# A change to a kernel

A Trainium2 kernel in raw Bass. Each change is traced through the code before it is run; then its result is given, and at the end why.

## The inputs

From the reference program:

~~~python
kernel_name = 'mk_conv_attn_hybrid_d2_conv_nchw256_r2_dcbaa4'
~~~

The reference program's inputs, by name, type and shape:

~~~text
x: float32 [4, 128, 32, 32]
L0_conv_Wq: float32 [16, 128]
L0_conv_bq: float32 [16]
L0_conv_Wk: float32 [16, 128]
L0_conv_bk: float32 [16]
L0_conv_Wv: float32 [128, 128]
L0_conv_bv: float32 [128]
L0_conv_gamma: float32 [1]
L1_attn_qkv_w: float32 [128, 2048]
L1_attn_qkv_b: float32 [2048]
L1_attn_lunchbox: float32 [128, 32]
L1_attn_proj_w: float32 [1024, 128]
L1_attn_proj_b: float32 [128]
L1_ffn_router_w: float32 [8, 128]
L1_ffn_w1: float32 [8, 341, 128]
L1_ffn_w2: float32 [8, 128, 341]
L1_ffn_w3: float32 [8, 341, 128]
~~~

## The kernel

This version passes the check below. Parts that the changes do not touch are left out, as marked.

~~~python
from contextlib import ExitStack
import concourse.bass as bass
from concourse import mybir
ALU = mybir.AluOpType
ACT = mybir.ActivationFunctionType
AX_X = mybir.AxisListType.X
F32 = mybir.dt.float32
F32R = mybir.dt.float32r
BF16 = mybir.dt.bfloat16
I32 = mybir.dt.int32
P = 128
C_IDENT = 0
# ... lines 13 to 16 left out
FFN_MAX = 72
# ... lines 18 to 22 left out
class Uses:
    def __init__(self, filled, drained, order):
        self.filled, self.drained = filled, drained
        self.at = {use: n for n, use in enumerate(order)}
        assert len(self.at) == len(order)
    def before(self, i, use, n=0):
        return self.at[use, i, n] + 1
    def after(self, i, use, n=0):
# ... lines 31 to 33 left out
def conv_attn_moe_kernel(nc, x, cst, tri, tokid, pad_ids, wqk, bqk, wvT, bvB, gammaB, wq, bq, lunch, wvD, bvD, wp, bpB,
                         routerT, w13, w2T, out):
    IMAGES, C, N = x.shape
    TILES = N // P
    TOKENS = IMAGES * N
    DQK = 16
    STACK = 4 * DQK
    HEADS = wp.shape[1]
    EXPERTS = routerT.shape[1]
    HID2 = w13.shape[2]
    HID = HID2 // 2
    CHUNK = -(-HID // 3)
    REGION = TOKENS + P
    EARLY_TILES = -(-(2 * (IMAGES - 1) * N - EXPERTS * (P - 1)) // P)
    FFN_TILES = 2 * TOKENS // P + EXPERTS - 1
    LATE_TILES = FFN_TILES - EARLY_TILES
# ... lines 50 to 52 left out
    HALVES = 2 * IMAGES
    SLOTS8 = 8
    EARLY_WORDS, LATE_WORDS = -(-EARLY_TILES // SLOTS8), -(-LATE_TILES // SLOTS8)
    H13 = 170
    W_A = HID2 // 2 + 1
    HALF = N // 2
# ... lines 59 to 62 left out
    y_dram = nc.dram_tensor("y_dram", [RESULTS, C], F32, kind="Internal").ap()
    with ExitStack() as ctx:
# ... lines 65 to 68 left out
        def sem(name):
            return ctx.enter_context(nc.semaphore(name))
# ... lines 71 to 80 left out
        wv_hi = sb("wv_hi", [P, HEADS * C], F32R)
# ... lines 82 to 95 left out
        qk_hi = sb("qk_hi", [P, N], F32R)
# ... lines 97 to 100 left out
        xt = sb("xt", [P, TILES, C])
# ... lines 102 to 113 left out
        ln1 = sb("ln1", [P, TILES, C])
        lnT = sb("lnT", [P, N])
        lnT_hi = sb("lnT_hi", [P, N], F32R)
        lnT_lo = sb("lnT_lo", [P, N], F32R)
# ... lines 118 to 129 left out
        t2 = sb("t2", [P, IMAGES * TILES, C])
        wp_raw = t2[:, (IMAGES - 1) * TILES:IMAGES * TILES, :]
# ... lines 132 to 149 left out
        gates = sb("gates", [P, 2, IMAGES * TILES])
        base = sb("base", [P, EXPERTS])
        tok = sb("tok", [P, 2 * TILES], I32)
        slots = sb("slots", [P, IMAGES, 2 * TILES], I32)
        counts = sb("counts", [1, EXPERTS])
        counts_i = sb("counts_i", [1, EXPERTS], I32)
        n_tiles, left = sb("n_tiles", [1, EXPERTS]), sb("left", [1, EXPERTS])
        some_ends, more_ends, ends = (sb(name, [1, EXPERTS]) for name in ("some_ends", "more_ends", "ends"))
        taken = sb("taken", [1, EXPERTS])
        offset, jump = sb("offset", [1, EXPERTS + 1]), sb("jump", [1, EXPERTS])
        past = sb("past", [1, EARLY_WORDS * SLOTS8, EXPERTS])
        expert_f, row_f = sb("expert_f", [1, EARLY_WORDS * SLOTS8]), sb("row_f", [1, EARLY_WORDS * SLOTS8])
        word_f = sb("word_f", [1, EARLY_WORDS])
# ... lines 163 to 168 stand in the diff
            assert used[0] <= TILES * N
            return spare[:, used[0] - cols:used[0]]
        w13_hi = place(W13).bitcast(F32R)
        x_rows = [place(XW) for _ in range(SLOTS8)]
        y_rows = [place(C) for _ in range(SLOTS8)]
# ... lines 174 to 180 stand in the diff
        bank_s = [psum(f"bank_s{h}", [P, N]) for h in range(2)]
        bank_c = [psum(f"bank_c{h}", [P, 512]) for h in range(2)]
        loaded = {n: sem(f"{n}_loaded") for n in ("cst", "wqk", "wv", "attn", "router", "w2", "tok")}
        x_loaded, w13_loaded, w13_parts = sem("x_loaded"), sem("w13_loaded"), sem("w13_parts")
        consts_made, pool_made = sem("consts_made"), sem("pool_made")
        K = TILES // 2
        def order_a(h):
            def next_image(i):
                return [("qk", i, 0), ("xt", i, 0), ("v", i, 0)] + [("scores", i, n) for n in range(TILES)] + [("rows", i, 0)]
            order, last = next_image(0), IMAGES - 1
            for i in range(IMAGES):
                if i > 0:
                    order += [("turned", i - 1, 1)] * (h == 1) + [("ln2", i - 1, h)] + [("route", i - 1, 0)] * (h == 0)
                if i < last:
                    order += next_image(i + 1)
# ... lines 196 to 199 left out
        def order_s(b):
            order = [("scores", 0, m) for m in range(K)]
            for i in range(IMAGES):
                order += [("rank", i - 1, 0)] * (i > 0 and b == 0) + [("vh", i, k) for k in range(HEADS // 2)]
                if i + 1 < IMAGES:
                    order += [("scores", i + 1, m) for m in range(K)]
            return order
        def order_c(b):
            return [use for i in range(IMAGES) for use in [("pv", i, k) for k in range(K)]
                    + [("ln1", i, 0), ("qsum" if b == 0 else "bias", i, 0), ("attn", i, 0)]]
        A = [Uses(sem(f"a_filled{h}"), sem(f"a_drained{h}"), order_a(h)) for h in range(2)]
        S = [Uses(sem(f"s_filled{b}"), sem(f"s_drained{b}"), order_s(b)) for b in range(2)]
        Cb = [Uses(sem(f"c_filled{b}"), sem(f"c_drained{b}"), order_c(b)) for b in range(2)]
        def routing(i, h):
            return (A[0], bank_a[0]) if i == IMAGES - 1 else (A[h], bank_a[h])
        def ranking(i):
            return (A[0], bank_a[0]) if i == IMAGES - 1 else (S[0], bank_s[0])
        stack_step, max_step = sem("stack_step"), sem("max_step")
        norm_step, gate_step = sem("norm_step"), sem("gate_step")
        rstd_ready, exp_ready = sem("rstd_ready"), sem("exp_ready")
        ids_added, ln2_copied = sem("ids_added"), sem("ln2_copied")
        xs_stored = [sem(f"xs_stored{i}") for i in range(IMAGES)]
        pads_made, surplus_stored, pads_placed, pads_stored = sem("pads_made"), sem("surplus_stored"), sem("pads_placed"), sem("pads_stored")
        STACK_STEPS, MAX_STEPS, NORM_STEPS, GATE_STEPS = 2, 4, 16, 23
        LN1_STEP, SECOND_STEP, BOTH_STEP, SLOT_STEP = 8, 6, 11, 15
        LN2_STEP = (12, 16)
        setup, den_ready, tok_step = sem("setup"), sem("den_ready"), sem("tok_step")
        heads_made, vh_high, lnT_high, lnT_low = sem("heads_made"), sem("vh_high"), sem("lnT_high"), sem("lnT_low")
        wv_turned, wv_high, g_step, bias_ready = sem("wv_turned"), sem("wv_high"), sem("g_step"), sem("bias_ready")
        G_STEPS = 3
        tables_ready, table_step, hidden_cleared = sem("tables_ready"), sem("table_step"), sem("hidden_cleared")
        w13_low = sem("w13_low")
        gathered = [sem(f"gathered{k}") for k in range(SLOTS8)]
# ... lines 233 to 239 stand in the diff
        out_kept, out_stored = sem("out_kept"), sem("out_stored")
        def at_least(eng, s, value):
            if not isinstance(value, int) or value > 0:
                eng.wait_ge(s, value)
        def gathered_value(t, k):
            return t // SLOTS8 * 16 + 16
        scattered_value = gathered_value
        ident = cst_s[:, C_IDENT:C_IDENT + P]
        block = ctx.enter_context(nc.Block())
        @block.sync
        def _(sp):
            sp.dma_start(xc[:], x[0]).then_inc(x_loaded, 16)
            sp.dma_start(wqk_s[:], wqk).then_inc(loaded["wqk"], 16)
            sp.dma_start(vec_s[:, 0:1], bqk).then_inc(loaded["wqk"], 16)
            sp.dma_start(vec_s[:, 1:2], gammaB).then_inc(loaded["wqk"], 16)
            sp.dma_start(cst_s[:], cst).then_inc(loaded["cst"], 16)
            sp.dma_start(tri_s[:], tri).then_inc(loaded["cst"], 16)
            sp.dma_start(wvT_s[:], wvT).then_inc(loaded["wv"], 16)
            sp.dma_start(bvB_s[:], bvB).then_inc(loaded["wv"], 16)
            for dst, src in ((wq_s, wq), (bq_s, bq), (lunch_s, lunch), (wvD_s, wvD), (bvD_s, bvD), (wp_raw, wp), (bpB_s, bpB)):
                sp.dma_start(dst if dst is wp_raw else dst[:], src).then_inc(loaded["attn"], 16)
            sp.dma_start(routerT_s[:], routerT).then_inc(loaded["router"], 16)
            sp.dma_start(tok[:], tokid).then_inc(loaded["tok"], 16)
            def load_x(i):
                sp.wait_ge(A[1].filled, A[1].full(i - 1, "v"))
                sp.dma_start(xc[:], x[bass.ds(i, 1)].rearrange("i c n -> c (i n)")).then_inc(x_loaded, 16)
            load_x(1)
            sp.wait_ge(pads_made, 1)
            sp.dma_start(xs_dram[SURPLUS:SURPLUS + EXPERTS * P, :].rearrange("(e p) c -> p e c", p=P), pads[:]).then_inc(surplus_stored, 16)
            sp.dma_start(w13_raw, w13.rearrange("p e h -> p (e h)")).then_inc(w13_loaded, 16)
            for i in range(2, IMAGES):
                load_x(i)
            last = IMAGES - 1
            sp.wait_ge(A[1].filled, A[1].full(last, "v"))
            sp.dma_start(w2_s[2], w2T[:, 2]).then_inc(loaded["w2"], 16)
            sp.wait_ge(wv_high, 3)
            sp.wait_ge(heads_made, 7)
            sp.dma_start(w2_s[1], w2T[:, 1]).then_inc(loaded["w2"], 16)
            sp.wait_ge(Cb[0].filled, Cb[0].full(last, "qsum"))
            sp.dma_start(w2_s[0], w2T[:, 0]).then_inc(loaded["w2"], 16)
            def load_rows(t, row):
                k = t % SLOTS8
                if t >= SLOTS8:
                    sp.wait_ge(scattered[k], scattered_value(t - SLOTS8, k))
                sp.dma_start(x_rows[k], xs_dram[bass.ds(row, P), :]).then_inc(gathered[k], 16)
            for c in Cb:
                sp.wait_ge(c.filled, c.full(last, "pv", K - 1))
            for half, (first, tiles) in enumerate(((0, EARLY_TILES), (EARLY_TILES, LATE_TILES))):
                sp.wait_ge(tables_ready, half + 1)
                if half == 0:
                    sp.wait_ge(surplus_stored, 16)
                    for i in range(last):
                        sp.wait_ge(xs_stored[i], 2 * TILES * 16)
                else:
                    sp.wait_ge(xs_stored[last], 2 * TILES * 16)
                    sp.wait_ge(pads_stored, EXPERTS * 16)
                for j in range(0, tiles, 4):
                    some = min(4, tiles - j)
                    rows = nc.values_load_multi_w_load_instructions(tables[half][1][0:1, j:j + some], engines=[mybir.EngineType.SP],
                                                                    min_val=0, max_val=SURPLUS + (EXPERTS - 1) * P)[1]
                    for n in range(some):
                        load_rows(first + j + n, rows[n])
            for k in range(SLOTS8):
                sp.wait_ge(scattered[k], scattered_value((FFN_TILES - 1 - k) // SLOTS8 * SLOTS8 + k, k))
            for h in range(HALVES):
                for k in range(2):
                    rows = y_dram[k * TOKENS + h * HALF:k * TOKENS + (h + 1) * HALF, :]
                    sp.dma_start(y_in[:, h, k], rows.rearrange("(n p) c -> p n c", p=P)).then_inc(y_loaded[h], 16)
            for h in range(HALVES):
                sp.wait_ge(out_kept, h + 1)
                sp.dma_start(out[h // 2, :, h % 2 * HALF:(h % 2 + 1) * HALF], y_out[h]).then_inc(out_stored, 16)
            sp.wait_ge(out_stored, 16 * HALVES)
        @block.tensor
        def _(pe):
            def mm(bank, lhsT, rhs, start=True, stop=True):
                return nc.tensor.matmul(bank, lhsT, rhs, start=start, stop=stop)
            def project_qk(i):
                pe.wait_ge(x_loaded, i * 16 + 16)
                for h in range(2):
                    pe.wait_ge(A[h].drained, A[h].before(i, "qk"))
                    mm(bank_a[h][:, :], wqk_s[:], xc[:, h * HALF:(h + 1) * HALF]).then_inc(A[h].filled, 1)
            def project_xt(i):
                for h in range(2):
                    pe.wait_ge(A[h].drained, A[h].before(i, "xt"))
# ... lines 324 to 327 left out
            def project_v(i):
                for h in range(2):
                    pe.wait_ge(A[h].drained, A[h].before(i, "v"))
                    for j in range(4):
                        n = 4 * h + j
                        last = mm(bank_a[h][:, j * C:(j + 1) * C], xc[:, n * P:(n + 1) * P], wvT_s[:])
                    last.then_inc(A[h].filled, 1)
            def scores_by_query(i, n):
                if n == 0:
                    pe.wait_ge(stack_step, i * STACK_STEPS + (STACK_STEPS + 1))
                for h in range(2):
                    pe.wait_ge(A[h].drained, A[h].before(i, "scores", n))
                    mm(bank_a[h][:, :], q_stack[0:STACK, n * P:(n + 1) * P],
                       k_stack[0:STACK, h * HALF:(h + 1) * HALF]).then_inc(A[h].filled, 1)
            def max_rows(i):
                pe.wait_ge(max_step, i * MAX_STEPS + MAX_STEPS)
                for h in range(2):
                    pe.wait_ge(A[h].drained, A[h].before(i, "rows"))
# ... lines 346 to 348 left out
            def scores_by_key(i, m):
                if m == 0:
                    for h in range(2):
                        pe.wait_ge(A[h].drained, A[h].after(i, "rows"))
                s = S[m % 2]
                pe.wait_ge(s.drained, s.before(i, "scores", m // 2))
                for h in range(2):
                    last = mm(bank_s[m % 2][:, h * HALF:(h + 1) * HALF], k_stack[:, m * P:(m + 1) * P],
                              q_stack[:, h * HALF:(h + 1) * HALF])
                last.then_inc(s.filled, 1)
            def weigh_values(i, n):
# ... lines 360 to 364 left out
                for m in range(TILES):
                    last = mm(bank_c[n % 2][:, 0:VCOLS], probs[:, m, n * P:(n + 1) * P], v_ext[:, m, :],
# ... lines 367 to 372 left out
            def turn_ln1(i, h):
                pe.wait_ge(norm_step, i * NORM_STEPS + LN1_STEP // 2 * (h + 1))
                pe.wait_ge(Cb[h].drained, Cb[h].before(i, "ln1"))
                turn_half(bank_c[h], ln1, h).then_inc(Cb[h].filled, 1)
            def turn_wv():
                pe.wait_ge(loaded["attn"], 16 * 7)
                for h in range(2):
                    for j in range(4):
                        last = nc.tensor.transpose(bank_c[h][:, j * C:(j + 1) * C], wvD_s[:, 4 * h + j, :], ident)
                    last.then_inc(wv_turned, 1)
                nc.tensor.transpose(bank_s[0][:, 0:P], bpB_s[:], ident).then_inc(wv_turned, 1)
            def head_sums(i):
                for h in range(2):
                    pe.wait_ge(Cb[h].drained, Cb[h].after(i, "ln1"))
                for hd in range(HEADS):
                    last = mm(bank_c[0][:, 2 * hd:2 * hd + 2], wq_s[:, hd * P:(hd + 1) * P], ln1_sum[:, :])
                last.then_inc(Cb[0].filled, 1)
            def head_values(i, hd):
                s = S[hd % 2]
                pe.wait_ge(s.drained, s.before(i, "vh", hd // 2))
                if hd == 0:
                    pe.wait_ge(lnT_high, 2 * i + 2)
                for n, (w, t) in enumerate(((wv_hi, lnT_hi), (wv_lo, lnT_hi), (wv_hi, lnT_lo))):
                    if hd == 0 and n == 2:
                        pe.wait_ge(lnT_low, 2 * i + 2)
                    for h in range(2):
                        last = mm(bank_s[hd % 2][:, h * HALF:(h + 1) * HALF], w[:, hd * C:(hd + 1) * C], t[:, h * HALF:(h + 1) * HALF],
                                  start=(n == 0), stop=(n == 2))
                last.then_inc(s.filled, 1)
            def biases(i):
                pe.wait_ge(g_step, i * G_STEPS + G_STEPS)
                pe.wait_ge(Cb[1].drained, Cb[1].before(i, "bias"))
                mm(bank_c[1][:, 0:HEADS], wp_sum[:], g_bv[:]).then_inc(Cb[1].filled, 1)
            def project_heads(i, pair, ks):
                h, r = pair // 2, pair % 2
                if ks.start == 0:
                    for s in S:
                        pe.wait_ge(s.drained, s.after(i, "vh", pair))
                    if r == 0:
                        pe.wait_ge(Cb[h].drained, Cb[h].before(i, "attn"))
                dst = bank_c[h][:, r * 2 * P:(r + 1) * 2 * P]
                for k in ks:
                    for n, (w, v) in enumerate(((wp_hi, vh_hi), (wp_lo, vh_hi), (wp_hi, vh_lo))):
                        last = mm(dst, w[:, k, :], v[:, 2 * r:2 * r + 2, k * P:(k + 1) * P],
# ... lines 417 to 419 left out
            def turn_out(i, h):
                uses, bank = routing(i, h)
                pe.wait_ge(Cb[h].drained, Cb[h].after(i, "attn"))
# ... lines 423 to 432 left out
            def route(i, h):
# ... lines 434 to 437 left out
                for n in range(4 * h, 4 * h + 4):
                    last = mm(bank_a[0][:, n * EXPERTS:(n + 1) * EXPERTS], lnT[:, n * P:(n + 1) * P], routerT_s[:])
                if h == 1:
                    last.then_inc(A[0].filled, 1)
            def rank(i):
# ... lines 443 to 447 left out
                mm(bank[:, 0:W], tri_s[:, 0:P], flat, stop=False)
                for n in range(1, TILES):
                    mm(bank[:, n * EXPERTS:W], tri_s[:, P:2 * P], flat[:, 0:W - n * EXPERTS], start=False, stop=False)
                for n in range(TILES):
                    last = mm(bank[:, W:W + EXPERTS], tri_s[:, P:2 * P], both[:, n, :], start=False, stop=(n == TILES - 1))
# ... lines 453 to 506 left out
            pe.wait_ge(loaded["wqk"], 48)
            project_qk(0)
            pe.wait_ge(loaded["cst"], 32)
            project_xt(0)
            pe.wait_ge(loaded["wv"], 32)
# ... lines 512 to 520 left out
            pe.wait_ge(loaded["router"], 16)
            pe.wait_ge(heads_made, 7)
            image(0, first=True)
            for i in range(1, IMAGES - 1):
                image(i)
            image(IMAGES - 1, last=True)
            final = IMAGES - 1
            def turn_x(t, k):
                if t == 0:
                    pe.wait_ge(A[1].drained, A[1].after(IMAGES - 2, "ln2", 1))
                at_least(pe, x_lo_ready, t)
                pe.wait_ge(gathered[k], gathered_value(t, k))
                nc.tensor.transpose(bank_a[1][:, 0:P], x_rows[k][:, 0:C], ident).then_inc(x_turned, 1)
            def hidden13(t, k, e):
# ... lines 535 to 538 left out
                at_least(pe, hidden_ready, t - 1)
                hi, lo = x_hi[k % 2], x_lo[k % 2]
                for h, cols in enumerate((slice(0, W_A), slice(W_A, HID2))):
                    dst = bank_s[k % 2][:, H13 + cols.start:H13 + cols.stop]
                    for n, (x_part, w_part) in enumerate(((hi, w13_hi), (hi, w13_lo), (lo, w13_hi))):
                        last = mm(dst, x_part, w_part.rearrange("p (e h) -> p e h", h=HID2)[:, bass.ds(e, 1), cols].rearrange("p a h -> p (a h)"), start=(n == 0), stop=(n == 2))
                last.then_inc(h13_ready, 1)
            def turn_hidden(t, k):
                pe.wait_ge(hidden_ready, t + 1)
                if t == 0:
                    pe.wait_ge(Cb[0].drained, Cb[0].after(final, "attn"))
                at_least(pe, hiddenT_ready, t)
                for c in range(3):
                    last = nc.tensor.transpose(bank_c[0][0:CHUNK, c * P:(c + 1) * P], hidden[k % 2][:, c * CHUNK:(c + 1) * CHUNK], ident)
                last.then_inc(hidden_turned, 1)
            def result(t, k, e):
                pe.wait_ge(hiddenT_ready, t + 1)
                if t == 0:
                    pe.wait_ge(Cb[1].drained, Cb[1].after(final, "attn"))
# ... lines 558 to 565 stand in the diff
                bits = (EXPERTS - 1).bit_length()
                number = nc.values_load_multi_w_load_instructions(tables[half][0][0:1, word:word + 1], engines=[mybir.EngineType.PE],
                                                                  min_val=0, max_val=EXPERTS ** SLOTS8 - 1)[1][0]
                for j in range(min(SLOTS8, tiles - word * SLOTS8)):
                    experts[first + word * SLOTS8 + j] = (number >> (bits * j)) & (EXPERTS - 1)
            def tile(t):
                if t < EARLY_TILES and t % SLOTS8 == 0:
                    load_experts(0, 0, t // SLOTS8, EARLY_TILES)
                if t >= EARLY_TILES and (t - EARLY_TILES) % SLOTS8 == 0:
                    if t == EARLY_TILES:
                        pe.wait_ge(tables_ready, 2)
                    load_experts(1, EARLY_TILES, (t - EARLY_TILES) // SLOTS8, LATE_TILES)
                hidden13(t, t % SLOTS8, experts[t])
                if t + 2 < FFN_TILES:
                    turn_x(t + 2, (t + 2) % SLOTS8)
                if t >= 1:
                    turn_hidden(t - 1, (t - 1) % SLOTS8)
                if t >= 2:
                    result(t - 2, (t - 2) % SLOTS8, experts[t - 2])
            pe.wait_ge(tables_ready, 1)
            turn_x(0, 0)
# ... lines 587 to 593 stand in the diff
                    turn_out(final, 1)
                if t == 1:
                    turn_ln2(final, 0)
                if t == 4:
                    turn_ln2(final, 1)
                if t == 5:
                    for h in range(2):
                        route(final, h)
                if t == 10:
                    rank(final)
            turn_hidden(FFN_TILES - 1, (FFN_TILES - 1) % SLOTS8)
            for t in (FFN_TILES - 2, FFN_TILES - 1):
                result(t, t % SLOTS8, experts[t])
            for h in range(HALVES):
# ... lines 608 to 611 left out
                for j in range(4):
                    for k in range(2):
                        last = mm(bank_a[h % 2][:, j * P:(j + 1) * P], y_in[:, h, k, j, :], ident, start=(k == 0), stop=(k == 1))
                last.then_inc(y_turned, 1)
        @block.scalar
        def _(act):
            def stack_sums(i):
                for h in range(2):
                    act.wait_ge(A[h].filled, A[h].full(i, "qk"))
                    act.wait_ge(stack_step, i * STACK_STEPS + 1)
                    nc.scalar.activation(qk_hi[:, h * HALF:(h + 1) * HALF], bank_a[h][:, :], ACT.Identity, bias=vec_s[:, 0:1])
                    nc.scalar.activation(qk_sum[:, h * HALF:(h + 1) * HALF], bank_a[h][:, :], ACT.Identity,
                                         bias=vec_s[:, 0:1]).then_inc(A[h].drained, 1)
            def keep_xt(i):
                for h in range(2):
                    if not isinstance(i, int) or i > 0:
                        act.wait_ge(Cb[h].drained, Cb[h].after(i - 1, "pv", K - 1))
                    act.wait_ge(A[h].filled, A[h].full(i, "xt"))
                    nc.scalar.copy(xt[:, 4 * h:4 * h + 4, :], bank_a[h][:, :].rearrange("p (n c) -> p n c", c=C)).then_inc(A[h].drained, 1)
            def max_rows(i):
                for h in range(2):
                    act.wait_ge(A[h].filled, A[h].full(i, "rows"))
                    nc.scalar.copy(q_stack[STACK:STACK + 2, h * HALF:(h + 1) * HALF],
                                   bank_a[h][STACK:STACK + 2, :]).then_inc(A[h].drained, 1)
            def exps(i, m):
                s = S[m % 2]
                act.wait_ge(s.filled, s.full(i, "scores", m // 2))
                nc.scalar.activation(probs[:, m, :], bank_s[m % 2][:, :], ACT.Exp, scale=DQK ** -0.5).then_inc(s.drained, 1)
            def split_w13(part):
                act.wait_ge(w13_loaded, 16)
# ... lines 642 to 647 stand in the diff
                    nc.scalar.copy(wv_hi[:, h * HALF:(h + 1) * HALF], bank_c[h][:, :]).then_inc(wv_high, 1)
                act.wait_ge(wv_turned, 3)
                nc.scalar.copy(bp_col[:], bank_s[0][:, 0:1]).then_inc(wv_high, 1)
            def keep_ln1T(i):
                for h in range(2):
                    act.wait_ge(Cb[h].filled, Cb[h].full(i, "ln1"))
                    nc.scalar.copy(by_stride(lnT_hi, h), bank_c[h][:, :].rearrange("c (p k) -> c p k", k=HEADS)).then_inc(lnT_high, 1)
                for h in range(2):
                    act.wait_ge(lnT_low, 2 * i + h + 1)
                    nc.scalar.activation(lnT[:, h * HALF:(h + 1) * HALF], bank_c[h][:, :], ACT.Identity,
                                         accum_out=ln1_sum[:, h:h + 1]).then_inc(Cb[h].drained, 1)
            def keep_head_values(i):
                act.wait_ge(g_step, i * G_STEPS + 2)
                for hd in range(HEADS):
                    s = S[hd % 2]
                    act.wait_ge(s.filled, s.full(i, "vh", hd // 2))
# ... lines 664 to 669 stand in the diff
                nc.scalar.copy(lnT[:, h * HALF:(h + 1) * HALF], bank[:, :]).then_inc(uses.drained, 1)
            def copy_ln2(i, h):
                act.wait_ge(norm_step, i * NORM_STEPS + LN2_STEP[h])
                nc.scalar.copy(ln2x(i)[:, 1, 4 * h:4 * h + 4, 0:C], ln2x(i)[:, 0, 4 * h:4 * h + 4, 0:C]).then_inc(ln2_copied, 1)
            def gate_exps(i):
                act.wait_ge(gate_step, i * GATE_STEPS + SECOND_STEP)
                nc.scalar.activation(prob[:].rearrange("p n e -> p (n e)"), logit[:].rearrange("p n e -> p (n e)"), ACT.Exp)
                nc.scalar.activation(second[:], lesser[:], ACT.Exp).then_inc(exp_ready, 1)
            def image(i, first=False, last=False):
# ... lines 679 to 699 left out
            image(0, first=True)
            for i in range(1, IMAGES - 1):
                image(i)
            image(IMAGES - 1, last=True)
            def silu(t, k):
                act.wait_ge(h13_ready, t + 1)
                at_least(act, hidden_ready, t - 1)
                nc.scalar.activation(silu1[k % 2], bank_s[k % 2][:, H13:H13 + HID], ACT.Silu).then_inc(silu_ready, 1)
            def high_part(t, k):
# ... lines 709 to 714 stand in the diff
                    act.wait_ge(scattered[k], scattered_value(t, k) - 16)
                nc.scalar.copy(y_rows[k], bank_c[1][:, 0:C]).then_inc(y_kept, 1)
            last = IMAGES - 1
            def tile(t):
# ... lines 719 to 724 stand in the diff
            high_part(1, 1)
            for t in range(FFN_TILES):
                tile(t)
                if t == 1:
                    keep_ln2T(last, 0)
                    copy_ln2(last, 0)
                if t == 4:
                    keep_ln2T(last, 1)
# ... lines 733 to 738 stand in the diff
                act.wait_ge(y_loaded[h], 32)
                for j in range(4):
                    last = nc.scalar.activation(y_in[:, h, 1, j, :], y_in[:, h, 1, j, :], ACT.Copy, scale=gates[:, 1, 4 * h + j:4 * h + j + 1])
                last.then_inc(y_scaled, 1)
        @block.vector
        def _(dve):
            V = nc.vector
            def step(ins, s, start, n):
                ins.then_inc(s, 1)
# ... lines 748 to 750 left out
            def make_stacks(i):
                for h in range(2):
                    dve.wait_ge(A[h].drained, A[h].after(i, "qk"))
                for k, (dst, lo) in enumerate(((q_stack, 0), (k_stack, STACK))):
                    rows = slice(lo, lo + STACK)
                    V.scalar_tensor_tensor(out=dst[0:STACK, :], in0=qk_hi[rows, :].bitcast(F32), scalar=cst_s[rows, C_LOW:C_LOW + 1],
                                           in1=qk_sum[rows, :], op0=ALU.mult, op1=ALU.add).then_inc(stack_step, 1)
# ... lines 758 to 767 left out
            def negate_max(i):
# ... lines 769 to 774 left out
                V.tensor_tensor(max_cols[:, :, STACK + 1], neg_max[:], neg_max_hi[:].bitcast(F32), ALU.subtract).then_inc(max_step, 1)
            def attended(i, n):
# ... lines 777 to 779 left out
                V.reciprocal(rden[:, n:n + 1], bank_c[n % 2][:, C:VCOLS]).then_inc(den_ready, 1)
                dve.wait_ge(den_ready, s0 + 1)
                V.scalar_tensor_tensor(out=t1[:, n, :], in0=bank_c[n % 2][:, 0:C], scalar=rden[:, n:n + 1],
                                       in1=xt[:, n, :], op0=ALU.mult, op1=ALU.add).then_inc(c.drained, 1)
# ... lines 784 to 789 left out
            def normalise(i, src, dst, tiles, which):
                dve.wait_ge(rstd_ready, i * 4 + (which + 1))
                for n in range(tiles.start, tiles.stop):
                    last = V.tensor_scalar(dst[:, n, :], src(n), mean_var[:, n, 0:1], rstd[:, n:n + 1], ALU.subtract, ALU.mult)
# ... lines 794 to 800 left out
            def head_weights(i):
                s0 = i * G_STEPS
                dve.wait_ge(Cb[0].filled, Cb[0].full(i, "qsum"))
                V.tensor_reduce(qsum[:], bank_c[0][:, 0:2 * HEADS].rearrange("p (h t) -> p h t", t=2), AX_X, ALU.add).then_inc(Cb[0].drained, 1)
# ... lines 805 to 808 left out
            def low_lnT(i):
                for h in range(2):
                    dve.wait_ge(lnT_high, 2 * i + h + 1)
                    V.tensor_tensor(by_stride(lnT_lo, h), bank_c[h][:, :].rearrange("c (p k) -> c p k", k=HEADS),
                                    by_stride(lnT_hi, h).bitcast(F32), ALU.subtract).then_inc(lnT_low, 1)
            def low_head_values(i, hd):
                s = S[hd % 2]
                dve.wait_ge(vh_high, i * HEADS + (hd + 1))
                V.scalar_tensor_tensor(out=vh_lo[:, hd % RING, :], in0=bank_s[hd % 2][:, :], scalar=g_head[:, hd:hd + 1],
                                       in1=vh_hi[:, hd % RING, :].bitcast(F32), op0=ALU.mult, op1=ALU.subtract).then_inc(s.drained, 1)
            def keep_bias(i):
                dve.wait_ge(Cb[1].filled, Cb[1].full(i, "bias"))
                V.tensor_scalar(out_bias[:], bank_c[1][:, 0:HEADS], bp_col[:, 0:1], None, ALU.add).then_inc(Cb[1].drained, 1)
            def keep_outT(i, h):
                if h == 0:
                    dve.wait_ge(Cb[1].drained, Cb[1].after(i, "bias"))
                dve.wait_ge(Cb[h].filled, Cb[h].full(i, "attn"))
                V.tensor_tensor(outT[:, h * HALF:(h + 1) * HALF].rearrange("c (n p) -> c n p", p=P), bank_c[h][:, :].rearrange("c (n p) -> c n p", p=P),
# ... lines 827 to 837 left out
            def norm2(i, h):
                if h == 0:
# ... lines 840 to 842 left out
                    V.tensor_scalar(ln2x(i)[:, :, :, C].bitcast(I32), tok[:].rearrange("p (k n) -> p k n", k=2), float(i * N), None,
# ... lines 844 to 854 left out
            def shift_logits(i):
# ... lines 856 to 859 left out
                V.tensor_tensor(logit[:], psl, bcast_e(mx), ALU.subtract).then_inc(A[0].drained, 1)
# ... lines 861 to 870 left out
            def pick_second(i):
                at = gate_chain(i, 5)
                at(V.tensor_reduce(lesser[:], others[:], AX_X, ALU.max))
                at(V.tensor_tensor(others[:], others[:], bcast_e(lesser[:]), ALU.subtract))
                pick_equal_to_max(at, others[:], 1)
                at(V.tensor_tensor(both[:], pick[:, 0], pick[:, 1], ALU.add))
            def set_gates(i):
                at = gate_chain(i, SLOT_STEP)
                g = [gates[:, k, bass.ds(i * TILES, TILES)] for k in range(2)]
# ... lines 880 to 902 left out
            def split_w13(k):
                part = slice(4 * k * HID2, 4 * (k + 1) * HID2)
                dve.wait_ge(w13_parts, k + 1)
                V.tensor_tensor(w13_lo[:, part], w13_raw[:, part], w13_hi[:, part].bitcast(F32), ALU.subtract).then_inc(w13_low, 1)
# ... lines 907 to 916 left out
            def tile_table(half, n_words, start_of):
                words, rows = tables[half]
                T = n_words * SLOTS8
# ... lines 920 to 923 left out
                V.tensor_tensor(jump[:], offset[:, 1:EXPERTS + 1], offset[:, 0:EXPERTS], ALU.subtract)
# ... lines 925 to 929 left out
                then(V.tensor_scalar(rows[:], row_f[:, 0:T], offset[:, 0:1], None, ALU.add))
                then(V.scalar_tensor_tensor(out=expert_f[:, 0:T], in0=expert_f[:, 0:T], scalar=float(EXPERTS - 1),
                                            in1=cst_s[0:1, C_DIGIT:C_DIGIT + T], op0=ALU.min, op1=ALU.mult))
                then(V.tensor_reduce(word_f[:, 0:n_words], expert_f[:, 0:T].rearrange("p (g k) -> p g k", k=SLOTS8), AX_X, ALU.add))
                V.tensor_copy(words[:], word_f[:, 0:n_words]).then_inc(tables_ready, 1)
            def early_table():
                dve.wait_ge(S[0].drained, S[0].after(IMAGES - 2, "rank"))
                then(V.tensor_tensor(counts_i[:], base[0:1, :], regions[0:1, 0:EXPERTS], ALU.subtract))
# ... lines 938 to 940 left out
                tile_table(0, EARLY_WORDS, lambda: V.tensor_tensor(offset[:, 0:EXPERTS], n_tiles[:], ends[:], ALU.subtract))
                then(V.tensor_tensor(taken[:], n_tiles[:], ends[:], ALU.subtract))
                then(V.tensor_scalar(taken[:], taken[:], float(EARLY_TILES), 0.0, ALU.add, ALU.max))
                then(V.tensor_tensor(taken[:], taken[:], n_tiles[:], ALU.min))
            def late_counts():
                then(V.tensor_tensor(counts[:], base[0:1, :], regions[0:1, 0:EXPERTS], ALU.subtract))
# ... lines 947 to 949 left out
                then(V.tensor_tensor(left[:], n_tiles[:], taken[:], ALU.subtract))
                tile_ends(left)
                then(V.tensor_tensor(taken[:], taken[:], left[:], ALU.add))
            def late_table():
                tile_table(1, LATE_WORDS, lambda: V.tensor_tensor(offset[:, 0:EXPERTS], taken[:], ends[:], ALU.subtract))
            def place_pads():
                dve.wait_ge(A[0].drained, A[0].after(IMAGES - 1, "rank"))
                V.tensor_scalar(pad_slots[:], base[:], cst_s[:, C_ROW:C_ROW + 1], None, ALU.add).then_inc(pads_placed, 1)
            def image(i, first=False, last=False):
                half_a, half_b, t1_tile = slice(0, 4), slice(4, 8), lambda n: t1[:, n, :]
                for n in range(TILES):
# ... lines 961 to 969 left out
                    if n == 5:
                        if not first:
                            shift_logits(i - 1)
                        normalise(i, t1_tile, ln1, half_a, 0)
# ... lines 974 to 979 left out
                normalise(i, t1_tile, ln1, half_b, 1)
# ... lines 981 to 1024 left out
                if last:
                    V.memset(hidden[0][:, HID:3 * CHUNK], 0.0)
                    V.memset(hidden[1][:, HID:3 * CHUNK], 0.0).then_inc(hidden_cleared, 1)
# ... lines 1028 to 1033 left out
            dve.wait_ge(loaded["wqk"], 48)
            dve.wait_ge(loaded["cst"], 32)
            dve.wait_ge(loaded["wv"], 32)
# ... lines 1037 to 1046 left out
            dve.wait_ge(loaded["attn"], 16 * 7)
            dve.wait_ge(loaded["tok"], 16)
# ... lines 1049 to 1056 left out
            V.tensor_tensor(wp_lo[:], wp_raw, wp_hi[:].bitcast(F32), ALU.subtract).then_inc(heads_made, 1)
            dve.wait_ge(wv_high, 3)
            for h in range(2):
                V.tensor_tensor(wv_lo[:, h * HALF:(h + 1) * HALF], bank_c[h][:, :], wv_hi[:, h * HALF:(h + 1) * HALF].bitcast(F32), ALU.subtract).then_inc(heads_made, 1)
            image(0, first=True)
            for i in range(1, IMAGES - 1):
                image(i)
            image(IMAGES - 1, last=True)
            last = IMAGES - 1
            def low_part(t, k):
                dve.wait_ge(x_hi_ready, t + 1)
                V.tensor_tensor(x_lo[k % 2], bank_a[1][:, 0:P], x_hi[k % 2].bitcast(F32), ALU.subtract).then_inc(x_lo_ready, 1)
            def multiply(t, k):
# ... lines 1070 to 1085 stand in the diff
                tile(t)
                if t == 0:
                    linear_attended(last, 1)
                if t == 2:
                    norm2(last, 1)
                if t == 4:
                    set_gates(last - 1)
                if t == 5:
                    shift_logits(last)
# ... lines 1095 to 1097 left out
                    pick_second(last)
                if t == 10:
                    keep_ranks(last)
                    place_pads()
                if t == 11:
                    set_slots(last)
                if t == 13:
                    late_counts()
                if t == 15:
# ... lines 1107 to 1113 stand in the diff
                    n = 4 * h + j
                    last = V.scalar_tensor_tensor(out=y_in[:, h, 0, j, :], in0=y_in[:, h, 0, j, :], scalar=gates[:, 0, n:n + 1],
                                                  in1=t2[:, n, :], op0=ALU.mult, op1=ALU.add)
                last.then_inc(y_added, 1)
            def keep_out(h):
                dve.wait_ge(y_turned, h + 1)
                V.tensor_copy(y_out[h], bank_a[h % 2][:, :]).then_inc(out_kept, 1)
            for h in range(HALVES):
                add_first(h)
# ... lines 1123 to 1126 left out
        def _(pool):
            G = nc.gpsimd
            G.memset(minus_half[:], -0.5).then_inc(pool_made, 1)
            pool.wait_ge(pool_made, 1)
            def rstds(i, which):
                tiles, step_ready = slice(4 * (which % 2), 4 * (which % 2) + 4), (3, 7, 11, 15)[which]
                pool.wait_ge(norm_step, i * NORM_STEPS + step_ready)
                G.tensor_tensor(rstd[:, tiles], var_eps[:, tiles], minus_half[:, tiles], ALU.pow).then_inc(rstd_ready, 1)
            def scatter_rows(i, ks):
                pool.wait_ge(gate_step, i * GATE_STEPS + SLOT_STEP)
                pool.wait_ge(ids_added, i + 1)
                pool.wait_ge(norm_step, i * NORM_STEPS + NORM_STEPS)
                pool.wait_ge(ln2_copied, 2 * i + 2)
                for k in ks:
                    G.indirect_dma_start(xs_dram, bass.IndirectOffsetOnAxis(ap=slots[:, i, k:k + 1], axis=0),
# ... lines 1142 to 1147 stand in the diff
                        pool.wait_ge(den_ready, i * TILES + n + 1)
                        k = 2 * TILES - 4 + (1, 3, 6, 7).index(n)
                        scatter_rows(i - 2, range(k, k + 1))
                    if which is not None:
                        rstds(i, which)
                for hd in range(HEADS):
                    pool.wait_ge(vh_high, i * HEADS + hd + 1)
                    if i == IMAGES - 1:
                        scatter_rows(i - 1, range(2 * hd, 2 * hd + 2))
# ... lines 1157 to 1162 stand in the diff
                        k = HEADS + m // 2
                        scatter_rows(i - 1, range(k, k + 1))
                if i < IMAGES - 1:
                    rstds(i, 3)
            last = IMAGES - 1
            G.memset(pads[:], 0.0).then_inc(pool_made, 1)
            pool.wait_ge(loaded["cst"], 32)
            G.tensor_scalar(pad_id[:], cst_s[:, C_TILE:C_TILE + EXPERTS], float(P), cst_s[:, C_ROW:C_ROW + 1], ALU.mult, ALU.add).then_inc(pool_made, 1)
            pool.wait_ge(pool_made, 3)
            G.tensor_scalar(pads[:, :, C].bitcast(I32), pad_id[:], float(2 * TOKENS + EXPERTS * P), None, ALU.add).then_inc(pads_made, 1)
            pool.wait_ge(surplus_stored, 16)
            G.tensor_scalar(pads[:, :, C].bitcast(I32), pad_id[:], float(2 * TOKENS), None, ALU.add).then_inc(pool_made, 1)
            pool.wait_ge(pool_made, 4)
            for i in range(IMAGES):
                image(i)
            def scatter(t, k):
                pool.wait_ge(y_kept, t + 1)
                G.indirect_dma_start(y_dram, bass.IndirectOffsetOnAxis(ap=x_rows[k][:, C:C + 1].bitcast(I32), axis=0), y_rows[k], None).then_inc(scattered[k], 16)
            for t in range(FFN_TILES):
                if t == 0:
                    rstds(last, 3)
                scatter(t, t % SLOTS8)
# ... lines 1185 to 1190 left out
def host_layout(np, ml, d):
# ... lines 1192 to 1207 left out
    tok = np.arange(2)[:, None, None] * tokens + np.arange(tiles)[None, :, None] * P + np.arange(P)[None, None, :]
    tok = tok.reshape(2 * tiles, P).T.astype(np.int32)
    cst = np.concatenate([ident, low, np.tile(experts - e, (P, 1)), np.tile(e * tokens, (P, 1)), np.tile(np.arange(FFN_MAX), (P, 1)),
                          np.arange(P)[:, None], np.tile(float(experts) ** (np.arange(FFN_MAX) % 8), (P, 1)),
                          np.tile(np.arange(P), (P, 1)), np.tile(tok[0] // P + (images - 1) * n // P, (P, 1))], 1).astype(np.float32)
    rows = np.arange(P)
    pad = [np.tile(2 * tokens + P * k + rows, tokens // P) for k in range(experts)]
    pad += [2 * tokens + P * (experts + k) + rows for k in range(experts)]
# ... lines 1216 to 1218 left out
    w2 = np.transpose(f["L1_ffn_w2"], (2, 0, 1))
    w2p = np.zeros((3 * chunk, experts, c), np.float32)
    w2p[:hid] = w2
    return {
        "x": f["x"].reshape(images, c, n), "cst": cst, "tri": tri, "tokid": tok, "pad_ids": pad,
        "wqk": np.concatenate([f["L0_conv_Wq"].T] * 4 + [f["L0_conv_Wk"].T] * 4, 1),
# ... lines 1225 to 1232 left out
        "w2T": w2p.reshape(3, chunk, experts, c).transpose(1, 0, 2, 3),
    }
_ORDER = ["x", "cst", "tri", "tokid", "pad_ids", "wqk", "bqk", "wvT", "bvB", "gammaB", "wq", "bq", "lunch", "wvD", "bvD", "wp",
          "bpB", "routerT", "w13", "w2T"]
# ... lines 1237 to 1254 left out
~~~

## The check

Each version is built for the chip and then run in the instruction-level simulator with its race detector on. The run must end, and the outputs must be finite and agree with the reference within bounds. A version can fail by a data race, a semaphore race, a deadlock, NaN or inf, wrong values, a read of memory that it has not written, or a refusal by the build. The simulator fills memory that was never written with NaN and refuses most reads of bytes that still belong to an earlier tile. The race detector takes semaphore waits and drains, with what follows from them, as order. Queue order serves between TensorE's matmuls and transposes, except in the row-tile case below; on another engine it does not order a compute instruction's write after an earlier compute instruction's read, whatever the distance. It also counts as data races, when nothing orders them, two engines on one PSUM bank and 32-partition quadrant, reads included; two matmuls from different row tiles of one tiling mode into one bank and quadrant; and two Pool instructions in which different Q7 cores both read or both write the same 16 partitions, the cores being counted from each operand's start partition. A wait on an engine's compute instruction covers its earlier compute instructions. Most reads of SBUF or PSUM bytes last written under another tensor's name are refused, padding included.

## Change 1, to the kernel above

~~~diff
--- before.py
+++ after.py
@@ -163,6 +163,8 @@
         tables = [(sb(f"words{k}", [1, words], I32), sb(f"rows{k}", [1, words * SLOTS8], I32)) for k, words in enumerate((EARLY_WORDS, LATE_WORDS))]
         x_hi, x_lo = ([part[:, b * P:(b + 1) * P] for b in range(2)] for part in (lnT_hi, lnT_lo))
         w2_s = [wq_s[0:CHUNK, :].rearrange("p (e c) -> p e c", c=C), wvD_s[0:CHUNK], xc[0:CHUNK, :].rearrange("p (e c) -> p e c", c=C)]
+        w2_hi = [wv_hi[0:CHUNK, :].rearrange("p (e c) -> p e c", c=C), ln1[0:CHUNK].bitcast(F32R), xt[0:CHUNK].bitcast(F32R)]
+        w2_lo = [raw.bitcast(F32R) for raw in w2_s]
         spare, used = probs[:].rearrange("p m n -> p (m n)"), [0]
         def place(cols):
             used[0] += cols
@@ -174,7 +176,8 @@
         spent = v_ext[:].rearrange("p n c -> p (n c)")
         silu1 = [place(HID), spent[:, 0:HID]]
         hidden = [qk_sum[:, k * 3 * CHUNK:(k + 1) * 3 * CHUNK] for k in range(2)]
-        hiddenT = [qk_hi[:].bitcast(F32)[:, k * 3 * P:(k + 1) * 3 * P].rearrange("p (k n) -> p k n", n=P) for k in range(2)]
+        hiddenT_hi, hiddenT_lo = ([part[:, (2 + 3 * b) * P:(5 + 3 * b) * P].rearrange("p (k n) -> p k n", n=P) for b in range(2)]
+                                  for part in (lnT_hi, lnT_lo))
         y_in = probs[:].rearrange("p m n -> p (m n)").rearrange("p (h k n c) -> p h k n c", k=2, n=4, c=C)
         y_out = [place_of[:, 4 * h:4 * h + 4, :].rearrange("p n c -> p (n c)") for place_of in (t1[:], ln1[:], spent[:, 0:TILES * C].rearrange("p (n c) -> p n c", c=C), xt[:]) for h in range(2)]
         bank_a = [psum(f"bank_a{h}", [P, 512]) for h in range(2)]
@@ -233,7 +236,8 @@
         scattered = [sem(f"scattered{k}") for k in range(SLOTS8)]
         x_turned, x_hi_ready, x_lo_ready = sem("x_turned"), sem("x_hi_ready"), sem("x_lo_ready")
         h13_ready, silu_ready, hidden_ready = sem("h13_ready"), sem("silu_ready"), sem("hidden_ready")
-        hidden_turned, hiddenT_ready = sem("hidden_turned"), sem("hiddenT_ready")
+        hidden_turned, hiddenT_high, hiddenT_ready = sem("hidden_turned"), sem("hiddenT_high"), sem("hiddenT_ready")
+        w2_high, w2_low = sem("w2_high"), sem("w2_low")
         y_ready, y_kept = sem("y_ready"), sem("y_kept")
         y_loaded = [sem(f"y_loaded{h}") for h in range(HALVES)]
         y_added, y_scaled, y_turned = sem("y_added"), sem("y_scaled"), sem("y_turned")
@@ -558,8 +562,10 @@
                 at_least(pe, y_kept, t)
                 for c in range(3):
                     rows = min(CHUNK, HID - c * CHUNK)
-                    last = mm(bank_c[1][:, 0:C], hiddenT[k % 2][0:rows, c, :],
-                              w2_s[c][0:rows, bass.ds(e, 1), :].rearrange("p a c -> p (a c)"), start=(c == 0), stop=(c == 2))
+                    hi, lo = hiddenT_hi[k % 2], hiddenT_lo[k % 2]
+                    for n, (h_part, w_part) in enumerate(((hi, w2_hi), (hi, w2_lo), (lo, w2_hi))):
+                        last = mm(bank_c[1][:, 0:C], h_part[0:rows, c, :], w_part[c][0:rows, bass.ds(e, 1), :].rearrange("p a c -> p (a c)"),
+                                  start=(c == 0 and n == 0), stop=(c == 2 and n == 2))
                 last.then_inc(y_ready, 1)
             experts = {}
             def load_experts(half, first, word, tiles):
@@ -587,7 +593,7 @@
             turn_x(1, 1)
             pe.wait_ge(w13_low, 2)
             pe.wait_ge(hidden_cleared, 1)
-            pe.wait_ge(loaded["w2"], 48)
+            pe.wait_ge(w2_low, 3)
             for t in range(FFN_TILES):
                 tile(t)
                 if t == 0:
@@ -642,6 +648,9 @@
                 for c in Cb:
                     act.wait_ge(c.filled, c.full(IMAGES - 1, "pv", K - 1))
                 nc.scalar.copy(w13_hi[:, part], w13_raw[:, part]).then_inc(w13_parts, 1)
+            def split_w2(c, n):
+                act.wait_ge(loaded["w2"], 16 * n)
+                nc.scalar.copy(w2_hi[c], w2_s[c]).then_inc(w2_high, 1)
             def keep_wv():
                 for h in range(2):
                     act.wait_ge(wv_turned, h + 1)
@@ -664,6 +673,8 @@
                     nc.scalar.activation(vh_hi[:, hd % RING, :], bank_s[hd % 2][:, :], ACT.Copy, scale=g_head[:, hd:hd + 1]).then_inc(vh_high, 1)
                     if i == IMAGES - 1 and hd in (1, 4):
                         split_w13(slice(4 * (hd // 4) * HID2, 4 * (hd // 4 + 1) * HID2))
+                    if i == IMAGES - 1 and hd >= 5:
+                        split_w2((2, 1, 0)[hd - 5], hd - 4)
             def keep_ln2T(i, h):
                 uses, bank = routing(i, h)
                 act.wait_ge(uses.filled, uses.full(i, "ln2", h))
@@ -709,6 +720,10 @@
                 act.wait_ge(x_turned, t + 1)
                 at_least(act, h13_ready, t - 1)
                 nc.scalar.copy(x_hi[k % 2], bank_a[1][:, 0:P]).then_inc(x_hi_ready, 1)
+            def high_hiddenT(t, k):
+                act.wait_ge(hidden_turned, t + 1)
+                at_least(act, y_ready, t - 1)
+                nc.scalar.copy(hiddenT_hi[k % 2][0:CHUNK], bank_c[0][0:CHUNK, 0:3 * P].rearrange("p (k n) -> p k n", n=P)).then_inc(hiddenT_high, 1)
             def keep_y(t, k):
                 act.wait_ge(y_ready, t + 1)
                 if not isinstance(t, int) or t >= SLOTS8:
@@ -719,6 +734,8 @@
                 silu(t, t % SLOTS8)
                 if t + 2 < FFN_TILES:
                     high_part(t + 2, (t + 2) % SLOTS8)
+                if t >= 1:
+                    high_hiddenT(t - 1, (t - 1) % SLOTS8)
                 if t >= 2:
                     keep_y(t - 2, (t - 2) % SLOTS8)
             high_part(0, 0)
@@ -733,6 +750,7 @@
                     copy_ln2(last, 1)
                 if t == 8:
                     gate_exps(last)
+            high_hiddenT(FFN_TILES - 1, (FFN_TILES - 1) % SLOTS8)
             for t in (FFN_TILES - 2, FFN_TILES - 1):
                 keep_y(t, t % SLOTS8)
             for h in range(HALVES):
@@ -1070,16 +1088,16 @@
                 dve.wait_ge(silu_ready, t + 1)
                 at_least(dve, hidden_turned, t - 1)
                 V.tensor_tensor(hidden[k % 2][:, 0:HID], silu1[k % 2], bank_s[k % 2][:, H13 + HID:H13 + HID2], ALU.mult).then_inc(hidden_ready, 1)
-            def keep_hiddenT(t, k):
-                dve.wait_ge(hidden_turned, t + 1)
-                at_least(dve, y_ready, t - 1)
-                V.tensor_copy(hiddenT[k % 2][0:CHUNK], bank_c[0][0:CHUNK, 0:3 * P].rearrange("p (k n) -> p k n", n=P)).then_inc(hiddenT_ready, 1)
+            def low_hiddenT(t, k):
+                dve.wait_ge(hiddenT_high, t + 1)
+                V.tensor_tensor(hiddenT_lo[k % 2][0:CHUNK], bank_c[0][0:CHUNK, 0:3 * P].rearrange("p (k n) -> p k n", n=P),
+                                hiddenT_hi[k % 2][0:CHUNK].bitcast(F32), ALU.subtract).then_inc(hiddenT_ready, 1)
             def tile(t):
                 multiply(t, t % SLOTS8)
                 if t + 2 < FFN_TILES:
                     low_part(t + 2, (t + 2) % SLOTS8)
                 if t >= 1:
-                    keep_hiddenT(t - 1, (t - 1) % SLOTS8)
+                    low_hiddenT(t - 1, (t - 1) % SLOTS8)
             low_part(0, 0)
             low_part(1, 1)
             for t in range(FFN_TILES):
@@ -1107,7 +1125,7 @@
                     late_table()
                 if t == 18:
                     set_gates(last)
-            keep_hiddenT(FFN_TILES - 1, (FFN_TILES - 1) % SLOTS8)
+            low_hiddenT(FFN_TILES - 1, (FFN_TILES - 1) % SLOTS8)
             def add_first(h):
                 dve.wait_ge(y_loaded[h], 32)
                 for j in range(4):
@@ -1142,6 +1160,9 @@
                                          ln2x(i)[:, k // TILES, k % TILES, :], None).then_inc(xs_stored[i], 16)
             def place_pad(e):
                 G.indirect_dma_start(xs_dram, bass.IndirectOffsetOnAxis(ap=pad_slots[:, e:e + 1], axis=0), pads[:, e, :], None).then_inc(pads_stored, 16)
+            def low_w2(n, c):
+                pool.wait_ge(w2_high, n + 1)
+                G.tensor_tensor(w2_lo[c], w2_s[c], w2_hi[c].bitcast(F32), ALU.subtract).then_inc(w2_low, 1)
             def image(i):
                 for n, which in ((1, None), (3, 0), (6, 1), (7, None)):
                     if i >= 2:
@@ -1157,6 +1178,9 @@
                     elif i >= 1:
                         scatter_rows(i - 1, range(hd, hd + 1))
                 rstds(i, 2)
+                if i == IMAGES - 1:
+                    for n, c in enumerate((2, 1, 0)):
+                        low_w2(n, c)
                 if 1 <= i < IMAGES - 1:
                     for m in range(1, TILES, 2):
                         pool.wait_ge(S[1].drained, S[1].after(i + 1, "scores", m // 2))
~~~

### Trace

1. The hunks in order.
 - SBUF aliases: `w2_hi[0]` on `wv_hi`, `w2_hi[1]` on `ln1`, `w2_hi[2]` on `xt`; `w2_lo` on the same bytes as `w2_s` (`wq_s`, `wvD_s`, `xc`).
 - `hiddenT` on `qk_hi` is replaced by `hiddenT_hi`/`hiddenT_lo` in `lnT_hi`/`lnT_lo`, columns 2P to 8P.
 - New semaphores `hiddenT_high`, `w2_high`, `w2_low`.
 - `result` makes nine matmuls into `bank_c[1]` in place of three.
 - PE waits `w2_low` 3 in place of `loaded["w2"]` 48.
 - ACT gets `split_w2(c, n)`, called for the last image at `hd >= 5`.
 - ACT gets `high_hiddenT`, called in `tile` and once after the loop.
 - DVE `keep_hiddenT` becomes `low_hiddenT`, in `tile` and once after the loop.
 - Pool gets `low_w2`, three times after `rstds(i, 2)` of the last image.

2. Aliases of `hiddenT_*`. With N = 8P, b = 0 takes columns 2P to 5P and b = 1 takes 5P to 8P. `x_hi`/`x_lo` take 0 to 2P, so nothing overlaps. Could head matmuls still read `lnT_hi` when the FFN writes there? `high_hiddenT(0)` waits `hidden_turned` 1, a transpose that PE issues after all of the final image's head matmuls. TensorE matmuls complete in program order, so this closes. The late `keep_ln2T` writes `lnT`, a different tensor.

3. The hiddenT handshake. `high_hiddenT(t)` waits `hidden_turned` t+1 and `y_ready` t-1, reads `bank_c[0]`, and increments `hiddenT_high`. `low_hiddenT(t)` waits `hiddenT_high` t+1, reads the same bank, and increments `hiddenT_ready`.
 - t = 0: no `y_ready` wait, transpose 0 done, ACT then DVE, then `result(0)` on `hiddenT_ready` 1.
 - t = 10: slot 0 was last read by `result(8)`, whose increment makes `y_ready` 9; the wait is for t-1 = 9.
 - Last trip: both sides make the call after the loop, so all counts reach FFN_TILES.
 `low_hiddenT` dropped its own `y_ready` wait. Is `hiddenT_lo` slot reuse still ordered? ACT took that wait before incrementing `hiddenT_high`, and DVE waits on that increment, so it is ordered. On `bank_c[0]`, ACT and DVE follow one another, and `turn_hidden(t)` waits `hiddenT_ready` t, which follows both reads. No bank conflict.

4. Can the tile pipeline lock? In PE's `tile(t)`, `turn_hidden(t-1)` comes before `result(t-2)`. ACT's `high_hiddenT(t-1)` needs `y_ready` t-2, from `result(t-3)` in PE's earlier tile. That closes. ACT's `keep_y(t-2)` comes after `high_hiddenT(t-1)`, which needs `turn_hidden(t-1)`, and that needs `hiddenT_ready` t-1. No cycle.

5. `result` matmuls. All nine go to one bank; start is true only at c = 0, n = 0, stop only at c = 2, n = 2. Both operands are float32r, start at partition 0, and use rows up to `min(CHUNK, HID - c*CHUNK)`, within the CHUNK rows written. The products hi·hi, hi·lo and lo·hi match the scheme in `hidden13`. `hidden_cleared` fills the hidden padding before the transposes.

6. Writes over old contents.
 - `wv_hi` (c = 0, hd = 7): ACT has waited `s.full(i, "vh", 3)` for hd = 7, the last reader of `wv_hi`, so PE is done.
 - `xt` (c = 2): `attended` reads it before `ln1` is normalised, long before head 5's value can exist. The chain runs through `norm_step`, `turn_ln1` and the `lnT_high` handshake.
 - `ln1` (c = 1): `turn_ln1` precedes. Whether `linear_attended` also reads `ln1` is in lines left out, so this stays open.

7. Now the loads that `split_w2` depends on. The SP queue holds:
 `sp.dma_start(w2_s[2], ...)` after `A[1].full(last, "v")`;
 `sp.dma_start(w2_s[1], ...)` after `wv_high` 3 and `heads_made` 7;
 `sp.dma_start(w2_s[0], ...)` after `Cb[0].full(last, "qsum")`.
 All three do `.then_inc(loaded["w2"], 16)`. No SP wait between them concerns an earlier one's completion. `wv_high` 3 and `heads_made` 7 are reached in the preamble, since `pe.wait_ge(heads_made, 7)` stands before image 0. The second DMA is therefore issued right behind the first.

8. The waits on that semaphore. `split_w2((2, 1, 0)[hd - 5], hd - 4)` gives: hd = 5, c = 2, wait 16; hd = 6, c = 1, wait 32; hd = 7, c = 0, wait 48. Does 16 mean that `w2_s[2]` has landed? Only if the first DMA completes first. The Trainium skill's page on DMA says completion is not FIFO per issuing engine. It also says that with two DMAs in flight sharing one semaphore, a wait can pass before the earlier one has landed, and it calls for one semaphore per in-flight slot.

9. Does something else order them? ACT at hd = 5 is past `act.wait_ge(g_step, ...)`, which follows the `qsum` matmuls. That lets the third DMA be issued; it proves no completion. Thus up to 48 increments from three DMAs may be under way while ACT waits for 16. The 16 can come from `w2_s[1]` alone, or from shares of several. ACT then reads `xc` with the DMA into it unproven. The same holds for 32 at hd = 6. Only 48 at hd = 7 covers all sources.

10. Is this kind of partial wait already safe elsewhere in the printed code? `x_loaded` is waited in steps of 16, but each `load_x` waits for `A[1].filled` of the previous image's `v`, which PE produces after that image's `x_loaded` wait. There one increment is consumed before the next DMA starts. `loaded["wqk"]` is waited at 48, `loaded["cst"]` and `loaded["wv"]` at 32, `loaded["attn"]` at 112. The removed wait on `loaded["w2"]` was for the full 48. The new 16 and 32 are different in kind.

11. The rest. `low_w2(n, c)` uses (2, 1, 0) in the same order as ACT, waits `w2_high` n+1, and writes in place over `w2_s[c]` after ACT's read. It is SBUF only, legal for Pool, and in0 and out coincide exactly. PE's `w2_low` 3 covers the last Pool instruction. Pool reaches these after `rstds(last, 2)`, which needs no FFN step in the printed lines.

12. Weighing. The hiddenT path, the matmul group and the Pool split hold. The fault is the waits for 16 and 32 on `loaded["w2"]`, which increments of different unordered DMAs can meet. It exists on every schedule, because no dependency orders the three completions. The resulting unordered read of `xc` is the same fault seen as a data race, but the wait comes first. The possible `ln1` overwrite stays open and would show later, in the values. The forecast is a semaphore race at `split_w2`'s first wait.

Verdict before the run: it fails with a semaphore race (chance of passing: 6 in 100).

### Result

The version failed with a semaphore race.

~~~text
SemaphoreRace: Activation (I-7799) waits for semaphore $105 w2_loaded >= 16, which can be met by SP (I-79) (incremented it to 16) and also by SP (I-84) (incremented it to 48): on hardware the wait may pass after either.
~~~

## Trying a fix

Steps 7 to 9 found this fault. The message's wait for 16 is `split_w2` at `hd == 5`; I-79, reaching 16, is the `w2_s[2]` load, and I-84, reaching 48, the `w2_s[0]` load. Each source needs its own semaphore; delaying loads would also serialise them.

~~~diff
--- before.py
+++ after.py
@@ -184,5 +184,5 @@
         bank_s = [psum(f"bank_s{h}", [P, N]) for h in range(2)]
         bank_c = [psum(f"bank_c{h}", [P, 512]) for h in range(2)]
-        loaded = {n: sem(f"{n}_loaded") for n in ("cst", "wqk", "wv", "attn", "router", "w2", "tok")}
+        loaded = {n: sem(f"{n}_loaded") for n in ("cst", "wqk", "wv", "attn", "router", "w2_0", "w2_1", "w2_2", "tok")}
         x_loaded, w13_loaded, w13_parts = sem("x_loaded"), sem("w13_loaded"), sem("w13_parts")
         consts_made, pool_made = sem("consts_made"), sem("pool_made")
@@ -276,10 +276,10 @@
             last = IMAGES - 1
             sp.wait_ge(A[1].filled, A[1].full(last, "v"))
-            sp.dma_start(w2_s[2], w2T[:, 2]).then_inc(loaded["w2"], 16)
+            sp.dma_start(w2_s[2], w2T[:, 2]).then_inc(loaded["w2_2"], 16)
             sp.wait_ge(wv_high, 3)
             sp.wait_ge(heads_made, 7)
-            sp.dma_start(w2_s[1], w2T[:, 1]).then_inc(loaded["w2"], 16)
+            sp.dma_start(w2_s[1], w2T[:, 1]).then_inc(loaded["w2_1"], 16)
             sp.wait_ge(Cb[0].filled, Cb[0].full(last, "qsum"))
-            sp.dma_start(w2_s[0], w2T[:, 0]).then_inc(loaded["w2"], 16)
+            sp.dma_start(w2_s[0], w2T[:, 0]).then_inc(loaded["w2_0"], 16)
             def load_rows(t, row):
                 k = t % SLOTS8
@@ -649,6 +649,6 @@
                     act.wait_ge(c.filled, c.full(IMAGES - 1, "pv", K - 1))
                 nc.scalar.copy(w13_hi[:, part], w13_raw[:, part]).then_inc(w13_parts, 1)
-            def split_w2(c, n):
-                act.wait_ge(loaded["w2"], 16 * n)
+            def split_w2(c):
+                act.wait_ge(loaded[f"w2_{c}"], 16)
                 nc.scalar.copy(w2_hi[c], w2_s[c]).then_inc(w2_high, 1)
             def keep_wv():
@@ -675,5 +675,5 @@
                         split_w13(slice(4 * (hd // 4) * HID2, 4 * (hd // 4 + 1) * HID2))
                     if i == IMAGES - 1 and hd >= 5:
-                        split_w2((2, 1, 0)[hd - 5], hd - 4)
+                        split_w2((2, 1, 0)[hd - 5])
             def keep_ln2T(i, h):
                 uses, bank = routing(i, h)
~~~

Each of the three semaphores now has one DMA and one wait for its full 16, so no other increment can meet that wait. `w2_high` carries the order on to Pool, and `w2_low` to PE. Two more semaphores are needed, against the 256 on the core, of which some are reserved. The main risk is a hidden second fault: left-out lines may still read `ln1` after `split_w2` overwrites it. `add_first` adds `t2`, so the residual before it is likely `t1`, which favours a pass. Chance of passing: 85 in 100.

The patched version passed the check.

The run confirms that the race is gone and that no other fault the check detects was behind it; the patched version was not run on a chip. The patch cures the fault, since each wait now counts only the load it reads. It gives up no overlap and no part of the change, for two semaphores more. The forecast guessed at left-out lines over `ln1`; the pass shows no fault there. Separate semaphores are not the only cure: a wait for the full 48 before each of the three copies would also be met only by all three loads, though it would hold the first copy for loads that it does not read. The printed code shows no other place to mend.

## Why change 1 failed

The deciding rule is the one step 8 takes from the Trainium skill's DMA page: completion is not FIFO per issuing engine, and DMAs in flight on one semaphore can satisfy a wait early. Before the change the only printed wait on the shared count was PE's `pe.wait_ge(loaded["w2"], 48)`, which needs all three loads. A chip could copy stale bytes of `xc` into `w2_hi[2]` (not run).

The trace in hindsight. The forecast before the first run was right. Step 8 decided it, with steps 7 and 9. Step 9 offered `w2_s[1]` alone or shares of several loads as the other source; the message names the increment to 48, the `w2_s[0]` load, which the same step had counted among the three that may be under way. Step 9 leans on `g_step` increments in lines left out. Step 6 left a doubt about readers of `ln1`; the patched version leaves that alias alone and passes the check, so the check finds no fault there.

To carry over. When a change adds a consumer that waits for part of a count fed by several DMAs, check whether every DMA that the wait does not count is ordered after that wait, or after the completion of the DMAs that it does count; if not, that wait does not prove which bytes landed, and a wait for the full total or on a separate semaphore does.
